# A change to a kernel

A Trainium2 kernel in Tile for eight cores. Each change is traced through the code before it is run; then its result is given, and at the end why.

## The inputs

From the reference program:

~~~python
kernel_name = 'mk_seq_postln_d2_jaxref_r8_fa47ae'
~~~

The reference program's inputs, by name, type and shape, before any split over the cores:

~~~text
L0_attn_hidden_states: bfloat16 [8, 256, 128]
L0_attn_in_proj_w: bfloat16 [512, 128]
L0_attn_conv_w: bfloat16 [256, 32, 4]
L0_attn_conv_b: bfloat16 [256]
L0_attn_ln_g: bfloat16 [256]
L0_attn_ln_b: bfloat16 [256]
L0_attn_fc_w: bfloat16 [128, 256]
L0_attn_fc_b: bfloat16 [128]
L0_attn_cproj_w: bfloat16 [256, 128]
L0_attn_cproj_b: bfloat16 [256]
L0_attn_out_w: bfloat16 [128, 256]
L0_ffn_gate_w: bfloat16 [8, 128]
L0_ffn_w1: bfloat16 [8, 128, 352]
L0_ffn_w2: bfloat16 [8, 352, 128]
L0_ffn_w3: bfloat16 [8, 128, 352]
L1_attn_Wqkv: bfloat16 [128, 384]
L1_attn_bqkv: bfloat16 [384]
L1_attn_Wout: bfloat16 [128, 128]
L1_attn_bout: bfloat16 [128]
L1_attn_omega: bfloat16 [8, 32]
L1_ffn_w1_w: bfloat16 [512, 128]
L1_ffn_w1_s: bfloat16 [512]
L1_ffn_w2_w: bfloat16 [512, 128]
L1_ffn_w2_s: bfloat16 [512]
L1_ffn_h1_w: bfloat16 [512, 512]
L1_ffn_h1_s: bfloat16 [512]
L1_ffn_h2_w: bfloat16 [512, 512]
L1_ffn_h2_s: bfloat16 [512]
L1_ffn_w3_w: bfloat16 [128, 512]
L1_ffn_w3_s: bfloat16 [128]
~~~

## The kernel

This version passes the check below.

~~~python
import ml_dtypes
import concourse.tile as tile
from concourse import bass, mybir
BF = mybir.dt.bfloat16
F32 = mybir.dt.float32
U32 = mybir.dt.uint32
ACTF = mybir.ActivationFunctionType
ALU = mybir.AluOpType
AX = mybir.AxisListType
EPS = 1e-5
ALL = ("core_a", "core_b", "hbm")
QUAD = ("core_a", "core_b")
def input_shard_spec():
    return {
        "L0_attn_hidden_states": (ALL, None, None),
        "L0_ffn_w2": (ALL, None, None),
        "L1_ffn_w1_w": (QUAD, None),
        "L1_ffn_w1_s": (QUAD,),
        "L1_ffn_w2_w": (QUAD, None),
        "L1_ffn_w2_s": (QUAD,),
        "L1_ffn_h1_w": (QUAD, "hbm"),
        "L1_ffn_h1_s": (QUAD,),
        "L1_ffn_h2_w": (QUAD, "hbm"),
        "L1_ffn_h2_s": (QUAD,),
        "L1_ffn_w3_w": (None, QUAD),
    }
def kernel(tc, ins, outs):
    nc = tc.nc
    V, S, G, T, Y = nc.vector, nc.scalar, nc.gpsimd, nc.tensor, nc.sync
    g = lambda n: ins[n][tuple(slice(None) for _ in ins[n].shape)]
    groups = [list(range(8))]
    nosync = lambda: mybir.DependencyInfo(mybir.DependencyClass.NoSync, mybir.DependencyReason.DATA)
    with tc.sbuf_pool(name="sb", bufs=1) as sb, tc.psum_pool(name="pa", bufs=5) as pa, tc.psum_pool(name="pb", bufs=2) as pb, tc.psum_pool(name="pw", bufs=1) as pw, tc.manual_schedule():
        def st(shape, dt=BF, name=None):
            return sb.tile(shape, dt, name=name, tag=name)
        def pA(name):
            return pa.tile([128, 512], F32, name=name, tag="a")
        def pB(name):
            return pb.tile([128, 512], F32, name=name, tag="b")
        def table(name, after):
            return S.preload_act_table_set(name)
        def behind(i, *after):
            return i
        x = st([128, 2, 128], name="x")
        inp = st([128, 4, 128], name="inp")
        cw = st([128, 2, 128], name="cw")
        fcw = st([128, 256], name="fcw")
        oww = st([128, 256], name="oww")
        cpj = st([128, 2, 128], name="cpj")
        gb = st([128, 512], name="gb")
        convb = st([128, 2], name="convb")
        fcb = st([128, 1], name="fcb")
        cpb = st([128, 2], name="cpb")
        gw = st([8, 128], name="gw")
        wE = st([128, 3, 128], name="wE")
        fw = {nm: st([128, n], name="f" + nm) for nm, n in (("h1", 256), ("h2", 256), ("w1", 128), ("w2", 128), ("w3", 128))}
        fs = {nm: st([128, 1], name="s" + nm) for nm in fw}
        w1 = st([128, 8, 352], name="w1")
        w3 = st([128, 8, 352], name="w3")
        wqkv = st([128, 384], name="wqkv")
        wout = st([128, 128], name="wout")
        bout = st([1, 128], name="bout")
        omega = st([8, 32], name="omega")
        ipw = g("L0_attn_in_proj_w")
        Y.dma_start(out=inp[:].rearrange("p (b c) d -> p b c d", b=2), in_=ipw.rearrange("(b p c) d -> p b c d", b=2, c=2))
        Y.dma_start(out=x[:], in_=g("L0_attn_hidden_states")[0].rearrange("(p t) d -> p t d", t=2))
        Y.dma_start(out=cw[:], in_=g("L0_attn_conv_w").rearrange("(c p) i k -> p c (i k)", p=128))
        t0 = table("silu_and_others", [])
        Y.dma_start(out=fcw[:], in_=g("L0_attn_fc_w"))
        Y.dma_start(out=gb[:, 0:256], in_=g("L0_attn_ln_g").unsqueeze(0).to_broadcast([128, 256]))
        w2s = g("L0_ffn_w2")[0]
        Y.dma_start(out=wE[:, 0:2, :], in_=w2s[0:256, :].rearrange("(j p) d -> p j d", p=128))
        Y.dma_start(out=oww[:], in_=g("L0_attn_out_w"))
        Y.dma_start(out=wE[0:96, 2, :], in_=w2s[256:352, :])
        Y.dma_start(out=gw[:], in_=g("L0_ffn_gate_w"))
        Y.dma_start(out=cpj[:], in_=g("L0_attn_cproj_w").rearrange("(c p) h -> p c h", p=128))
        Y.dma_start(out=gb[:, 256:512], in_=g("L0_attn_ln_b").unsqueeze(0).to_broadcast([128, 256]))
        for nm in ("h1", "h2", "w1", "w2", "w3"):
            Y.dma_start(out=fw[nm][:], in_=g("L1_ffn_%s_w" % nm))
        for e in (0, 2, 5):
            n = 2 if e == 0 else 3
            for nm, tl in (("w1", w1), ("w3", w3)):
                Y.dma_start(out=tl[:, e : e + n, :], in_=g("L0_ffn_" + nm)[e : e + n].rearrange("e d h -> d e h"))
        Y.dma_start(out=wqkv[:], in_=g("L1_attn_Wqkv"))
        bv = st([128, 128], name="bv")
        bcol = st([128, 2], name="bcol")
        with nc.allow_non_contiguous_dma(reason="small vectors"):
            Y.dma_start(out=bcol[:], in_=g("L1_attn_bqkv")[0:256].rearrange("(c p) -> p c", p=128))
        wz = st([128, 256], name="wz")
        V.memset(wz[:], 0.0)
        convbd = [st([128, 512], name="convbd%d" % c) for c in range(2)]
        for c in range(2):
            V.memset(convbd[c][:], 0.0)
        ph = st([128, 2, 260], name="ph")
        V.memset(ph[:, :, 0:4], 0.0)
        ones_t = st([128, 128], name="ones_t")
        V.memset(ones_t[:], 1.0)
        ident = st([128, 128], name="ident")
        G.memset(ident[:], 0.0)
        G.affine_select(out=ident[:], in_=ident[:], pattern=[[-1, 128]], compare_op=ALU.not_equal, fill=1.0, base=0, channel_multiplier=1)
        cmat = st([128, 128], name="cmat")
        G.memset(cmat[:], -1.0 / 128)
        G.affine_select(out=cmat[:], in_=cmat[:], pattern=[[-1, 128]], compare_op=ALU.not_equal, fill=127.0 / 128, base=0, channel_multiplier=1)
        identn = st([128, 128], name="identn")
        V.tensor_scalar(out=identn[:], in0=ident[:], scalar1=-1.0 / 256, scalar2=None, op0=ALU.mult)
        on_c = st([128, 1], name="on_c")
        ecol = st([128, 1], name="ecol")
        eps_hi = float(ml_dtypes.bfloat16(EPS))
        G.memset(ecol[:], 0.0)
        G.memset(ecol[0:1, :], eps_hi)
        G.memset(ecol[32:33, :], EPS - eps_hi)
        on_c2 = st([128, 1], name="on_c2")
        nhalf = st([128, 2], F32, name="nhalf")
        epsc = st([128, 1], F32, name="epsc")
        for tl, v_ in ((on_c2, 1.0 / 256), (nhalf, -0.5), (on_c, 1.0 / 128), (epsc, EPS)):
            G.memset(tl[:], v_)
        G.memset(wE[96:128, 2, :], 0.0)
        with nc.allow_non_contiguous_dma(reason="small vectors"):
            G.dma_start(out=convb[:], in_=g("L0_attn_conv_b").rearrange("(c p) -> p c", p=128))
            G.dma_start(out=fcb[:], in_=g("L0_attn_fc_b").rearrange("(p c) -> p c", c=1))
            G.dma_start(out=cpb[:], in_=g("L0_attn_cproj_b").rearrange("(c p) -> p c", p=128))
            G.dma_start(out=omega[:], in_=g("L1_attn_omega"))
            for nm in ("h1", "h2", "w1", "w2", "w3"):
                G.dma_start(out=fs[nm][:], in_=g("L1_ffn_%s_s" % nm).rearrange("(p t) -> p t", t=1))
        iota8 = st([128, 8], F32, name="iota8")
        G.iota(iota8[:], pattern=[[1, 8]], base=0, channel_multiplier=0, allow_small_or_imprecise_dtypes=True)
        sel8 = st([8, 16, 8], name="sel8")
        G.tensor_copy(out=sel8[:], in_=ident[0:8, 0:8].unsqueeze(1).to_broadcast([8, 16, 8]))
        ngbd = st([128, 512], name="ngbd")
        ngb3 = ngbd[:].rearrange("p (h m) -> p h m", h=16)
        kvm = st([128, 4, 8], name="kvm")
        kvk = st([128, 4 * 160], name="kvk")
        ksm = st([128, 4, 4], name="ksm")
        vx = st([128, 2, 4, 64], name="vx")
        ombd = st([128, 512], name="ombd")
        wos = st([128, 1], F32, name="wos")
        woc = st([128, 128], name="woc")
        bos = st([1, 1], F32, name="bos")
        boc = st([128, 128], name="boc")
        oms = st([128, 32], name="oms")
        woj = st([128, 128], name="woj")
        boj = st([1, 128], name="boj")
        dump = pw.tile([128, 512], F32, name="dump", tag="w")
        def warm(n, cols=256):
            for _ in range(n):
                T.matmul(dump[:, 0:cols], lhsT=wz[:, 0:128], rhs=wz[:, 0:cols], start=True, stop=True)
        e2 = st([128, 8, 384], name="e2")
        evf = st([128, 8, 896], name="evf")
        every = st([128, 8, 256], name="every")
        with tc.collective(replica_groups=groups, shared_outs=[e2[:], evf[:], every[:]], sems=6) as cc:
            sem_e, sem_f, *sem_o = cc.sems
            warm(9)
            xT = st([128, 256], name="xT")
            inT = st([128, 512], name="inT")
            cwt = st([128, 2, 4, 32], name="cwt")
            xps = pA("xps")
            ips = [pA("ips"), pA("ips")]
            def transpose_in(b):
                for c in range(2):
                    T.matmul(ips[b][:, c * 128 : c * 128 + 128], lhsT=inp[:, 2 * b + c, :], rhs=ident[:], start=True, stop=True)
            transpose_in(0)
            for t in range(2):
                T.matmul(xps[:, t * 128 : t * 128 + 128], lhsT=x[:, t, :], rhs=ident[:], start=True, stop=True)
            transpose_in(1)
            V.tensor_copy(out=xT[:].rearrange("d (p t) -> d t p", t=2), in_=xps[:, 0:256].rearrange("d (t p) -> d t p", t=2))
            V.transpose(out=cwt[:].rearrange("p c k o -> p (c k) o"), in_=cw[:].rearrange("p c (i k) -> p c k i", k=4))
            for c in range(2):
                for q in range(4):
                    V.tensor_copy(out=convbd[c][32 * q : 32 * q + 32].rearrange("p (k o) -> p k o", k=4)[:, :, 32 * q : 32 * q + 32], in_=cwt[32 * q : 32 * q + 32, c])
            for b in range(2):
                S.copy(out=inT[:, b * 256 : b * 256 + 256].rearrange("d (p c) -> d c p", c=2), in_=ips[b][:, 0:256].rearrange("d (c p) -> d c p", c=2))
            fcg = st([128, 256], name="fcg")
            fmean = st([128, 1], name="fmean")
            fsum = st([128, 2], F32, name="fsum")
            fjunk = st([128, 256], F32, name="fjunk")
            V.scalar_tensor_tensor(out=fcg[:], in0=fcw[:], scalar=1.0, in1=gb[:, 0:256], op0=ALU.mult, op1=ALU.mult, accum_out=fmean[:])
            pp = [pA("pp"), pA("pp")]
            for c in range(2):
                T.matmul(pp[c][:, 0:256], lhsT=inT[:, c * 128 : c * 128 + 128], rhs=xT[:], start=True, stop=True)
            S.copy(out=ph[:, 0, 4:260], in_=pp[0][:, 0:256])
            S.copy(out=ph[:, 1, 4:260], in_=pp[1][:, 0:256])
            gate = pA("gate")
            for c in range(2):
                T.matmul(gate[:, c * 256 : c * 256 + 256], lhsT=inT[:, 256 + c * 128 : 384 + c * 128], rhs=xT[:], start=True, stop=True)
            sg = st([128, 2, 256], name="sg")
            behind(S.activation(out=sg[:].rearrange("a b c -> a (b c)"), in_=gate[:], func=ACTF.Silu), t0)
            wsum = st([128, 3], F32, name="wsum")
            wj = st([128, 128], name="wj")
            def expert_mean(j):
                S.activation(out=wj[:], in_=wE[:, j, :], func=ACTF.Copy, scale=1.0 / 128, accum_out=wsum[:, j : j + 1])
            expert_mean(0)
            expert_mean(1)
            h = st([128, 2, 256], name="h")
            hsq = st([128, 2, 256], name="hsq")
            cv = [pA("cv"), pA("cv")]
            def conv(c):
                for k in range(4):
                    T.matmul(cv[c][:, 0:256], lhsT=convbd[c][:, k * 128 : k * 128 + 128], rhs=ph[:, c, 1 + k : 257 + k], start=(k == 0), stop=(k == 3))
            def conv_out(c):
                V.scalar_tensor_tensor(out=h[:, c, :], in0=cv[c][:, 0:256], scalar=convb[:, c : c + 1], in1=sg[:, c, :], op0=ALU.add, op1=ALU.mult)
                if c == 0:
                    S.activation(out=hsq[:, c, :], in_=h[:, c, :], func=ACTF.Square)
                else:
                    V.tensor_tensor(out=hsq[:, c, :], in0=h[:, c, :], in1=h[:, c, :], op=ALU.mult)
            seen = st([128, 4], name="seen")
            def see(i, a):
                V.tensor_copy(out=seen[:, i : i + 1], in_=a)
            see(0, sg[:, 0, 0:1])
            conv(0)
            conv(1)
            ops = pA("ops")
            for c in range(2):
                T.matmul(ops[:, c * 128 : c * 128 + 128], lhsT=oww[:, c * 128 : c * 128 + 128], rhs=cmat[:], start=True, stop=True)
            fps = pA("fps")
            for c in range(2):
                T.matmul(fps[:, c * 128 : c * 128 + 128], lhsT=fcg[:, c * 128 : c * 128 + 128], rhs=ident[:], start=True, stop=False)
                T.matmul(fps[:, c * 128 : c * 128 + 128], lhsT=fmean[:].to_broadcast([128, 128]), rhs=identn[:], start=False, stop=True)
            owT = st([128, 256], name="owT")
            conv_out(0)
            S.copy(out=owT[:], in_=ops[:, 0:256])
            conv_out(1)
            fcT = st([128, 256], name="fcT")
            wpT = st([128, 128], name="wpT")
            gwT = st([128, 8], name="gwT")
            rc1 = pB("rc1")
            T.matmul(rc1[:, 0:256], lhsT=cmat[:], rhs=xT[:], start=True, stop=False)
            warm(2)
            mp = pA("mp")
            for t in range(2):
                for c in range(2):
                    T.matmul(mp[:, t : t + 1], lhsT=h[:, c, t * 128 : t * 128 + 128], rhs=on_c2[:], start=(c == 0), stop=(c == 1))
            ep = pA("ep")
            for t in range(2):
                for c in range(2):
                    T.matmul(ep[:, t : t + 1], lhsT=hsq[:, c, t * 128 : t * 128 + 128], rhs=on_c2[:], start=(c == 0), stop=(c == 1))
            for c in range(2):
                T.matmul(rc1[:, 0:256], lhsT=owT[:, c * 128 : c * 128 + 128], rhs=h[:, c, :], start=False, stop=False)
            m2 = st([128, 2], F32, name="m2")
            S.activation(out=m2[:], in_=mp[:, 0:2], func=ACTF.Square)
            S.copy(out=fcT[:], in_=fps[:, 0:256])
            ui = st([128, 2], F32, name="ui")
            see(1, m2[:, 0:1])
            V.scalar_tensor_tensor(out=ui[:], in0=ep[:, 0:2], scalar=EPS, in1=m2[:], op0=ALU.add, op1=ALU.subtract)
            ri = st([128, 2], name="ri")
            G.tensor_tensor(out=ri[:], in0=ui[:], in1=nhalf[:], op=ALU.pow)
            zp = pA("zp")
            for c in range(2):
                T.matmul(zp[:, 0:256], lhsT=fcT[:, c * 128 : c * 128 + 128], rhs=h[:, c, :], start=(c == 0), stop=(c == 1))
            zs = st([128, 256], F32, name="zs")
            S.copy(out=zs[:], in_=zp[:, 0:256])
            wpp = pA("wpp")
            for c in range(2):
                T.matmul(wpp[:, 0:128], lhsT=cpj[:, c, :], rhs=owT[:, c * 128 : c * 128 + 128], start=(c == 0), stop=(c == 1))
            bpp = pA("bpp")
            T.matmul(bpp[:, 128:136], lhsT=gw[:], rhs=ident[0:8, 0:8], start=True, stop=True)
            T.matmul(bpp[:, 136:168], lhsT=sel8[:].rearrange("a b c -> a (b c)"), rhs=omega[:], start=True, stop=True)
            S.copy(out=wpT[:], in_=wpp[:, 0:128])
            expert_mean(2)
            S.copy(out=gwT[:], in_=bpp[:, 128:136])
            V.scalar_tensor_tensor(out=fjunk[:], in0=fcw[:], scalar=1.0, in1=gb[:, 256:512], op0=ALU.mult, op1=ALU.mult, accum_out=fsum[:, 1:2])
            b1 = st([128, 1], F32, name="b1")
            V.tensor_tensor(out=b1[:], in0=fsum[:, 1:2], in1=fcb[:], op=ALU.add)
            wEc = st([128, 3, 128], name="wEc")
            G.tensor_tensor(out=wEc[:], in0=wE[:], in1=wsum[:].unsqueeze(2).to_broadcast([128, 3, 128]), op=ALU.subtract)
            cc.remote_dma_broadcast_einops(e2[:], wEc[:].rearrange("p j d -> p (j d)"), remote_sem=sem_e, repeat="R p f -> S p R f")
            dg = {}
            def diagonal(nm):
                dg[nm] = st([128, 128], name="dg" + nm)
                V.tensor_scalar(out=dg[nm][:], in0=(cmat if nm == "w3" else ident)[:], scalar1=fs[nm][:, 0:1], scalar2=None, op0=ALU.mult)
            for nm in ("h1", "h2", "w1"):
                diagonal(nm)
            mineF = st([128, 896], name="mineF")
            tp = [pA("tp"), pB("tp")]
            def transpose_share(names, p):
                col = 0
                for nm, n in names:
                    for k in range(n):
                        T.matmul(p[:, col : col + 128], lhsT=fw[nm][:, k * 128 : k * 128 + 128], rhs=dg[nm][:], start=True, stop=True)
                        col += 128
            def spread(r, name, pool=pA):
                rb = pool(name)
                for t in range(2):
                    T.matmul(rb[:, t * 128 : t * 128 + 128], lhsT=r[:, t : t + 1].to_broadcast([128, 128]), rhs=ident[:], start=True, stop=True)
                return rb
            rbi = spread(ri, "rbi")
            transpose_share((("h1", 2), ("h2", 2)), tp[0])
            for c in range(2):
                T.matmul(rc1[:, 0:256], lhsT=owT[:, c * 128 : c * 128 + 128], rhs=cpb[:, c : c + 1].to_broadcast([128, 256]), start=False, stop=False)
            zr = st([128, 256], F32, name="zr")
            see(2, zs[:, 0:1])
            V.tensor_tensor(out=zr[:], in0=zs[:], in1=rbi[:, 0:256], op=ALU.mult)
            for nm in ("w2", "w3"):
                diagonal(nm)
            S.copy(out=mineF[:, 0:256], in_=tp[0][:, 0:256])
            V.tensor_copy(out=mineF[:, 256:512], in_=tp[0][:, 256:512])
            transpose_share((("w1", 1), ("w2", 1), ("w3", 1)), tp[1])
            warm(1)
            sm = st([128, 256], name="sm")
            S.activation(out=sm[:], in_=zr[:], func=ACTF.Silu, bias=b1[:, 0:1])
            S.activation(out=oms[:], in_=bpp[:, 136:168], func=ACTF.Copy, scale=-2.0)
            table("natural_log_exp_and_others", [])
            T.matmul(rc1[:, 0:256], lhsT=wpT[:], rhs=sm[:], start=False, stop=True)
            warm(2)
            cc.wait_inc(sem_e, 16, acquire=[e2[:]])
            G.memset(ngbd[:], -0.5)
            G.affine_select(out=ngb3, in_=ngb3, pattern=[[-8, 16], [0, 32]], compare_op=ALU.is_ge, fill=0.0, base=0, channel_multiplier=1)
            G.affine_select(out=ngb3, in_=ngb3, pattern=[[8, 16], [0, 32]], compare_op=ALU.is_ge, fill=0.0, base=7, channel_multiplier=-1)
            G.tensor_tensor(out=ombd[:].rearrange("p (h m) -> p h m", h=16), in0=oms[:].unsqueeze(1).to_broadcast([128, 16, 32]), in1=ngb3, op=ALU.mult)
            onem = st([128, 128], name="onem")
            bcf = st([128, 2], F32, name="bcf")
            bk2 = st([128, 1], F32, name="bk2")
            omh, omb = st([128, 512], name="omh"), st([128, 512], name="omb")
            epsv, epsd = st([128, 128], name="epsv"), st([128, 16], name="epsd")
            def epsilon(tl, v_):
                hi = float(ml_dtypes.bfloat16(v_))
                G.memset(tl[:], 0.0)
                G.memset(tl[0:32, :], hi)
                G.memset(tl[32:64, :], v_ - hi)
            def attention_constants():
                G.tensor_copy(out=bcf[:], in_=bcol[:])
                G.tensor_tensor(out=bk2[:], in0=bcf[:, 1:2], in1=bcf[:, 1:2], op=ALU.add)
                G.memset(onem[:], 1.0 / 128)
                epsilon(epsv, 4 * EPS)
            def den_constants():
                G.memset(boc[:], 0.0)
                G.memset(kvm[:], 0.0)
                for q in range(4):
                    G.memset(kvm[32 * q : 32 * q + 32, q, :], 1.0)
                epsilon(epsd, 4e-6)
                G.tensor_tensor(out=omh[:], in0=ngbd[:], in1=bcf[:, 1:2].to_broadcast([128, 512]), op=ALU.mult)
            def late_constants():
                G.tensor_tensor(out=omb[:], in0=omh[:], in1=ombd[:], op=ALU.add)
                G.memset(vx[:], 1.0)
                G.tensor_tensor(out=woc[:], in0=wout[:], in1=wos[:, 0:1].to_broadcast([128, 128]), op=ALU.subtract)
                G.tensor_tensor(out=boc[0:1, :], in0=bout[:], in1=bos[:, 0:1].to_broadcast([1, 128]), op=ALU.subtract)
                G.memset(kvk[:], 0.0)
            half = [slice(0, 128), slice(128, 256)]
            r1b, sq1 = (st([128, 256], name=nm) for nm in ("r1b", "sq1"))
            for X in range(2):
                V.tensor_copy(out=r1b[:, half[X]], in_=rc1[:, half[X]])
            for X in range(2):
                V.tensor_tensor(out=sq1[:, half[X]], in0=r1b[:, half[X]], in1=r1b[:, half[X]], op=ALU.mult)
            lg = pA("lg")
            for X in range(2):
                T.matmul(lg[:, X * 8 : X * 8 + 8], lhsT=r1b[:, half[X]], rhs=gwT[:], start=True, stop=True)
            vp1 = [pA("vp1"), pA("vp1")]
            for X in range(2):
                T.matmul(vp1[X][:, 0:1], lhsT=ones_t[:], rhs=ecol[:], start=True, stop=False)
            for X in range(2):
                T.matmul(vp1[X][:, 0:1], lhsT=sq1[:, half[X]], rhs=on_c[:], start=False, stop=True)
            m8 = st([128, 2, 8], F32, name="m8")
            i8 = st([128, 2, 8], U32, name="i8")
            for t in range(2):
                V.max(out=m8[:, t, :], in_=lg[:, t * 8 : t * 8 + 8])
            pair = lambda nm, shape, dt=F32: [st(shape, dt, name=nm + "%d" % X) for X in range(2)]
            lv1, r1, ex, es, rs, pr = pair("lv1", [128, 1]), pair("r1", [128, 1]), pair("ex", [128, 8]), pair("es", [128, 1]), pair("rs", [128, 1]), pair("pr", [128, 8], BF)
            for X in range(2):
                S.activation(out=lv1[X][:], in_=vp1[X][:, 0:1], func=ACTF.Ln)
            r1c = pair("r1c", [128, 1], BF)
            S.activation(out=r1[0][:], in_=lv1[0][:], func=ACTF.Exp, scale=-0.5)
            S.activation(out=r1[1][:], in_=lv1[1][:], func=ACTF.Exp, scale=-0.5)
            x1 = st([128, 256], name="x1")
            def spread_rstd(X):
                rb1 = pA("rb1")
                T.matmul(rb1[:, 0:128], lhsT=r1c[X][:].to_broadcast([128, 128]), rhs=ident[:], start=True, stop=True)
                return rb1
            warm(5)
            ld1 = st([128, 2, 8], F32, name="ld1")
            for t in range(2):
                V.max_index(out=i8[:, t, :], in_max=m8[:, t, :], in_values=lg[:, t * 8 : t * 8 + 8])
                if t == 0:
                    V.tensor_tensor(out=ld1[:], in0=lg[:, 0:16].rearrange("p (t e) -> p t e", t=2), in1=m8[:, :, 0:1].to_broadcast([128, 2, 8]), op=ALU.subtract)
            for X in range(2):
                S.activation(out=ex[X][:], in_=ld1[:, X, :], func=ACTF.Exp, scale=r1[X][:, 0:1], accum_out=es[X][:])
            table("silu_and_others", [])
            ma, mb = pair("ma", [128, 8]), pair("mb", [128, 8])
            def chosen(m, X, k):
                V.tensor_tensor(out=m[X][:], in0=iota8[:], in1=i8[:, X, k : k + 1].to_broadcast([128, 8]), op=ALU.is_equal)
            def mask(X):
                V.tensor_tensor(out=ma[X][:], in0=ma[X][:], in1=mb[X][:], op=ALU.add)
            chosen(ma, 0, 0)
            chosen(mb, 0, 1)
            V.tensor_copy(out=r1c[0][:], in_=r1[0][:])
            rb1a = spread_rstd(0)
            warm(3)
            mask(0)
            chosen(mb, 1, 1)
            def gates(X):
                V.reciprocal(out=rs[X][:], in_=es[X][:])
            def gate_out(X):
                V.scalar_tensor_tensor(out=pr[X][:], in0=ex[X][:], scalar=rs[X][:, 0:1], in1=ma[X][:], op0=ALU.mult, op1=ALU.mult)
            gates(0)
            chosen(ma, 1, 0)
            gate_out(0)
            V.tensor_tensor(out=x1[:, half[0]], in0=r1b[:, half[0]], in1=rb1a[:, 0:128], op=ALU.mult)
            mask(1)
            V.tensor_copy(out=r1c[1][:], in_=r1[1][:])
            gates(1)
            xs = st([128, 2, 8, 128], name="xs")
            def spread_gates(X, es, sp):
                for i, e in enumerate(es):
                    T.matmul(sp[:, i * 128 : i * 128 + 128], lhsT=pr[X][:, e : e + 1].to_broadcast([128, 128]), rhs=ident[:], start=True, stop=True)
                return sp
            def scale_quad(q, sp):
                X, Q = divmod(q, 2)
                sps = sb.tile([128, 4, 128], BF, name="sps", tag="sps", bufs=3)
                S.copy(out=sps[:].rearrange("p j t -> p (j t)"), in_=sp[:])
                G.tensor_tensor(out=xs[:, X, 4 * Q : 4 * Q + 4, :], in0=sps[:], in1=x1[:, half[X]].unsqueeze(1).to_broadcast([128, 4, 128]), op=ALU.mult)
            def scale(sp, o, e, n):
                V.tensor_tensor(
                    out=xs[:, 0, e : e + n, :],
                    in0=sp[:, o * 128 : o * 128 + n * 128].rearrange("p (j t) -> p j t", j=n),
                    in1=x1[:, half[0]].unsqueeze(1).to_broadcast([128, n, 128]),
                    op=ALU.mult,
                )
            sps = [None] * 4
            pdram = tc.dram_tile([4, 128], BF, name="pdram")
            pspread = st([128, 4, 128], name="pspread")
            sp0 = [spread_gates(0, es_, pA("sp0")) for es_ in ((0,), (1,), (2, 3))]
            sp0.append(spread_gates(0, (4, 5, 6, 7), pB("sp")))
            rb1b = spread_rstd(1)
            scale(sp0[0], 0, 0, 1)
            scale(sp0[1], 0, 1, 1)
            scale(sp0[2], 0, 2, 2)
            gate_out(1)
            with nc.allow_non_contiguous_dma(reason="gate columns"):
                Y.dma_start(out=pdram[:].rearrange("e t -> t e"), in_=pr[1][:, 4:8])
            Y.dma_start(out=pspread[:], in_=pdram[:].unsqueeze(0).to_broadcast([128, 4, 128]))
            Y.dma_start(out=bv[:], in_=g("L1_attn_bqkv")[256:384].unsqueeze(0).to_broadcast([128, 128]))
            Y.dma_start(out=wout[:], in_=g("L1_attn_Wout"))
            Y.dma_start(out=bout[:], in_=g("L1_attn_bout").unsqueeze(0))
            scale(sp0[3], 0, 4, 2)
            V.tensor_tensor(out=x1[:, half[1]], in0=r1b[:, half[1]], in1=rb1b[:, 0:128], op=ALU.mult)
            rc2 = [None, None]
            units = []
            for q in range(4):
                X, Q = divmod(q, 2)
                e = 4 * Q
                units += [(X, ((e, 0), (e, 1), (e + 1, 0), (e + 1, 1))), (X, ((e + 2, 0), (e + 2, 1), (e + 3, 0), (e + 3, 1))), (X, tuple((e + i, 2) for i in range(4)))]
            def up(u):
                X, tl = units[u]
                P = 96 if tl[0][1] == 2 else 128
                hs = sb.tile([128, 512], BF, name="hs", tag="hs", bufs=4)
                hh = sb.tile([128, 512], BF, name="hh", tag="hh", bufs=6)
                def project(p, o, w, ts):
                    for i, (e, j) in enumerate(ts):
                        T.matmul(p[0:P, o + i * 128 : o + i * 128 + 128], lhsT=w[:, e, j * 128 : j * 128 + P], rhs=xs[:, X, e, :], start=True, stop=True)
                if u in (0, 11):
                    parts = [(slice(i * 256, i * 256 + 256), pA("hp")) for i in range(2)]
                    for i, (c, hp) in enumerate(parts):
                        for o, w in ((0, w1), (256, w3)):
                            project(hp, o, w, tl[2 * i : 2 * i + 2])
                    parts = [(c, hp[0:P, 0:256], hp[0:P, 256:512]) for c, hp in parts]
                else:
                    h1 = pA("h1")
                    h3 = pA("h3")
                    project(h1, 0, w1, tl)
                    project(h3, 0, w3, tl)
                    parts = [(slice(0, 512), h1[0:P, :], h3[0:P, :])]
                def gated():
                    for c, a, b in parts:
                        S.activation(out=hs[0:P, c], in_=a, func=ACTF.Silu)
                        V.tensor_tensor(out=hh[0:P, c], in0=hs[0:P, c], in1=b, op=ALU.mult)
                return gated, hh, P
            def down(u, hh, P):
                X, tl = units[u]
                for i, (e, j) in enumerate(tl):
                    T.matmul(rc2[X][:, 0:128], lhsT=e2[0:P, e, j * 128 : j * 128 + 128], rhs=hh[0:P, i * 128 : i * 128 + 128], start=(u % 6 == 0 and i == 0), stop=(u % 6 == 5 and i == 3))
            def residual(X):
                T.matmul(rc2[X][:, 0:128], lhsT=cmat[:], rhs=x1[:, half[X]], start=False, stop=False)
            sq2, rcb2 = (st([128, 256], name=nm) for nm in ("sq2", "rcb2"))
            x2 = st([128, 256], name="x2")
            kT, ksq, qT, qsq = (st([128, 256], name=nm) for nm in ("kT", "ksq", "qT", "qsq"))
            va = st([128, 1], F32, name="va")
            ra = st([128, 1], name="ra")
            def first_rstd():
                T.matmul(dump[:, 0:1], lhsT=sq2[:, half[0]], rhs=on_c[:], start=True, stop=True)
                V.tensor_scalar(out=va[:], in0=dump[:, 0:1], scalar1=EPS, scalar2=None, op0=ALU.add)
                V.tensor_copy(out=rcb2[:, half[0]], in_=rc2[0][:, 0:128])
                G.tensor_tensor(out=ra[:], in0=va[:], in1=nhalf[:, 0:1], op=ALU.pow)
            def first_spread():
                rba = pA("rba")
                T.matmul(rba[:, 0:128], lhsT=ra[:].to_broadcast([128, 128]), rhs=ident[:], start=True, stop=True)
                return rba
            pend = []
            for u in range(12):
                gated, hh, P = up(u)
                if u == 10:
                    first_rstd()
                    late_constants()
                gated()
                pend.append((u, hh, P))
                if u == 0:
                    scale(sp0[3], 2, 6, 2)
                if u == 1:
                    sps[2] = spread_gates(1, (0, 1, 2, 3), dump)
                    S.copy(out=mineF[:, 512:896], in_=tp[1][:, 0:384])
                    rc2[0] = pB("rc2")
                if u == 2:
                    scale_quad(2, sps[2])
                    rc2[1] = pB("rc2")
                if u == 3:
                    attention_constants()
                    G.tensor_tensor(out=xs[:, 1, 4:8, :], in0=pspread[:], in1=x1[:, half[1]].unsqueeze(1).to_broadcast([128, 4, 128]), op=ALU.mult)
                    cc.remote_dma_broadcast_einops(evf[:], mineF[:], remote_sem=sem_f, repeat="R p f -> S p R f")
                    cc.wait_inc(sem_f, 16, acquire=[evf[:]])
                    den_constants()
                if u == 4:
                    residual(0)
                if u == 7:
                    S.activation(out=woj[:], in_=wout[:], func=ACTF.Copy, scale=1.0 / 128, accum_out=wos[:, 0:1])
                if u == 8:
                    S.activation(out=boj[:], in_=bout[:], func=ACTF.Copy, scale=1.0 / 128, accum_out=bos[:, 0:1])
                if u not in (0, 1, 2, 6, 10):
                    down(*pend.pop(0))
                if u == 9:
                    S.activation(out=sq2[:, half[0]], in_=rc2[0][:, 0:128], func=ACTF.Square)
            residual(1)
            for n_, a in enumerate(pend):
                if n_ == len(pend) - 2:
                    rba = first_spread()
                down(*a)
            V.tensor_tensor(out=x2[:, half[0]], in0=rcb2[:, half[0]], in1=rba[:, 0:128], op=ALU.mult)
            table("natural_log_exp_and_others", [])
            heads = lambda a: a.rearrange("p (j d) -> p j d", j=4)
            kf = st([128, 2, 512], name="kf")
            qf = [st([128, 4, 128], name="qf%d" % X) for X in range(2)]
            kfp, qfp = [None] * 2, [None] * 2
            def project_kqv(p, src):
                T.matmul(p[:, 0:128], lhsT=wqkv[:, 128:256], rhs=src, start=True, stop=True)
                T.matmul(p[:, 128:256], lhsT=wqkv[:, 0:128], rhs=src, start=True, stop=True)
                T.matmul(p[:, 256:384], lhsT=src, rhs=wqkv[:, 256:384], start=True, stop=True)
            def k_part(X, lhsT, rhs, first, last):
                T.matmul(kfp[X][:], lhsT=lhsT, rhs=rhs, start=first, stop=last)
            def q_part(X, w, rhs, first, last, js=(0, 1, 2, 3)):
                for j in js:
                    T.matmul(qfp[X][:, j * 128 : j * 128 + 128], lhsT=w[:, j * 128 : j * 128 + 128], rhs=rhs, start=(first and j == 0), stop=(last and j == 3))
            def k_exp(X):
                S.activation(out=kf[:, X, :], in_=kfp[X][:], func=ACTF.Exp)
            def q_exp(X):
                S.activation(out=qf[X][:].rearrange("p j t -> p (j t)"), in_=qfp[X][:], func=ACTF.Exp)
            A, B = half
            kpa, qpa, vb = pA("kpa"), pA("qpa"), pA("vb")
            T.matmul(kpa[:, 0:128], lhsT=wqkv[:, 128:256], rhs=x2[:, A], start=True, stop=True)
            T.matmul(qpa[:, 0:128], lhsT=wqkv[:, 0:128], rhs=x2[:, A], start=True, stop=True)
            T.matmul(dump[:, 0:128], lhsT=x2[:, A], rhs=wqkv[:, 256:384], start=True, stop=True)
            T.matmul(vb[:, 0:128], lhsT=onem[:], rhs=epsv[:], start=True, stop=False)
            kfp[1] = pA("kfp")
            k_part(1, bcol[:, 1:2].to_broadcast([128, 128]), omb[:], True, False)
            S.activation(out=sq2[:, B], in_=rc2[1][:, 0:128], func=ACTF.Square)
            S.activation(out=qT[:, A], in_=qpa[:, 0:128], func=ACTF.Identity, bias=bcf[:, 0:1])
            T.matmul(vb[:, 0:128], lhsT=onem[:], rhs=sq2[:, B], start=False, stop=True)
            V.tensor_scalar(out=kT[:, A], in0=kpa[:, 0:128], scalar1=bcf[:, 1:2], scalar2=None, op0=ALU.add)
            V.tensor_copy(out=rcb2[:, B], in_=rc2[1][:, 0:128])
            V.tensor_tensor(out=ksq[:, A], in0=kT[:, A], in1=kT[:, A], op=ALU.mult)
            V.tensor_tensor(out=qsq[:, A], in0=qT[:, A], in1=qT[:, A], op=ALU.mult)
            lvb = st([128, 128], F32, name="lvb")
            rbb = st([128, 128], name="rbb")
            S.activation(out=lvb[:], in_=vb[:, 0:128], func=ACTF.Ln)
            S.activation(out=rbb[:], in_=lvb[:], func=ACTF.Exp, scale=-0.5)
            V.tensor_tensor(out=vx[:, 0, :, 0:32], in0=heads(dump[:, 0:128]), in1=heads(bv[:]), op=ALU.add)
            kfp[0] = pA("kfp")
            k_part(0, kT[:, A], ombd[:], True, False)
            kpb, qvb = pA("kpb"), pA("qvb")
            T.matmul(kpb[:, 0:128], lhsT=wqkv[:, 128:256], rhs=rcb2[:, B], start=True, stop=True)
            T.matmul(qvb[:, 0:128], lhsT=wqkv[:, 0:128], rhs=rcb2[:, B], start=True, stop=True)
            T.matmul(qvb[:, 128:256], lhsT=rcb2[:, B], rhs=wqkv[:, 256:384], start=True, stop=True)
            k_part(0, ksq[:, A], ngbd[:], False, True)
            k_exp(0)
            qfp[0] = pA("qfp")
            q_part(0, ombd, qT[:, A], True, False)
            q_part(0, ngbd, qsq[:, A], False, True)
            k0, q0 = (st([128, 128], name=nm) for nm in ("k0", "q0"))
            V.tensor_tensor(out=k0[:], in0=kpb[:, 0:128], in1=rbb[:], op=ALU.mult)
            V.tensor_tensor(out=x2[:, B], in0=rcb2[:, B], in1=rbb[:], op=ALU.mult)
            V.scalar_tensor_tensor(out=ksq[:, B], in0=k0[:], scalar=bk2[:, 0:1], in1=k0[:], op0=ALU.add, op1=ALU.mult)
            V.tensor_tensor(out=q0[:], in0=qvb[:, 0:128], in1=rbb[:], op=ALU.mult)
            k_part(1, k0[:], ombd[:], False, False)
            T.matmul(dump[:, 0:1], lhsT=rbb[:], rhs=on_c[:], start=True, stop=True)
            k_part(1, ksq[:, B], ngbd[:], False, True)
            kvp = pA("kvp")
            def kv_part(t):
                for j in range(4):
                    T.matmul(kvp[:, j * 64 : j * 64 + 64], lhsT=kf[:, t, j * 128 : j * 128 + 128], rhs=vx[:, t, j, :], start=(t == 0 and j == 0), stop=(t == 1 and j == 3))
            kv_part(0)
            V.tensor_scalar(out=qT[:, B], in0=q0[:], scalar1=bcf[:, 0:1], scalar2=None, op0=ALU.add)
            V.tensor_tensor(out=qsq[:, B], in0=qT[:, B], in1=qT[:, B], op=ALU.mult)
            V.scalar_tensor_tensor(out=vx[:, 1, :, 0:32], in0=heads(qvb[:, 128:256]), scalar=dump[:, 0:1], in1=heads(bv[:]), op0=ALU.mult, op1=ALU.add)
            qfp[1] = pA("qfp")
            q_part(1, ombd, qT[:, B], True, False)
            q_part(1, ngbd, qsq[:, B], False, True)
            q_exp(0)
            k_exp(1)
            q_exp(1)
            rc3 = [pB("rc3"), pB("rc3")]
            kv_part(1)
            kvp4 = kvp[:, 0:256].rearrange("p (j c d) -> p j c d", j=4, c=2)
            V.tensor_tensor(out=ksm[:], in0=kvp4[:, :, 1, 0:4], in1=kvm[:, :, 0].unsqueeze(1).to_broadcast([128, 4, 4]), op=ALU.mult)
            V.tensor_tensor(
                out=kvk[:].rearrange("p (j s) -> p j s", s=160)[:, :, 0:32],
                in0=kvp4[:, :, 0, :],
                in1=kvm[:].rearrange("p a b -> p (a b)").unsqueeze(1).to_broadcast([128, 4, 32]),
                op=ALU.mult,
            )
            for X in range(2):
                T.matmul(rc3[X][:, 0:128], lhsT=cmat[:], rhs=x2[:, half[X]], start=True, stop=False)
                T.matmul(rc3[X][:, 0:128], lhsT=boc[:], rhs=ones_t[:], start=False, stop=False)
            denp = [pA("denp"), pA("denp")]
            for X in range(2):
                T.matmul(denp[X][:, 0:16], lhsT=onem[:], rhs=epsd[:], start=True, stop=False)
            for X in range(2):
                for j in range(4):
                    T.matmul(denp[X][:, 4 * j : 4 * j + 4], lhsT=qf[X][:, j, :], rhs=ksm[:, j, :], start=False, stop=(j == 3))
            nump = [pA("nump"), pA("nump")]
            for X in range(2):
                for j in range(4):
                    T.matmul(nump[X][:, 0:128], lhsT=kvk[:, j * 128 : j * 128 + 128], rhs=qf[X][:, j, :], start=(j == 0), stop=(j == 3))
            tiles = lambda nm, shape, dt=BF: [st(shape, dt, name=nm + "%d" % X) for X in range(2)]
            ld, rd, num, at = tiles("ld", [128, 16], F32), tiles("rd", [128, 16, 8]), tiles("num", [128, 128], F32), tiles("at", [128, 128])
            sq3, rcb3 = tiles("sq3", [128, 128]), tiles("rcb3", [128, 128])
            x3 = st([128, 256], name="x3")
            lv3, r3 = tiles("lv3", [128, 1], F32), tiles("r3", [128, 1])
            for X in range(2):
                S.activation(out=ld[X][:], in_=denp[X][:, 0:16], func=ACTF.Ln)
            for X in range(2):
                S.activation(out=rd[X][:], in_=ld[X][:].unsqueeze(2).to_broadcast([128, 16, 8]), func=ACTF.Exp, scale=-1.0)
            for X in range(2):
                V.tensor_copy(out=num[X][:], in_=nump[X][:, 0:128])
            rsp = [None] * 2
            for X in range(2):
                rsp[X] = pA("rsp")
                T.matmul(rsp[X][:, 0:128], lhsT=rd[X][:].rearrange("p h d -> p (h d)"), rhs=ident[:], start=True, stop=True)
                V.tensor_tensor(out=at[X][:], in0=num[X][:], in1=rsp[X][:, 0:128], op=ALU.mult)
            warm(2)
            for X in range(2):
                T.matmul(rc3[X][:, 0:128], lhsT=woc[:], rhs=at[X][:], start=False, stop=True)
                S.activation(out=sq3[X][:], in_=rc3[X][:, 0:128], func=ACTF.Square)
                V.tensor_copy(out=rcb3[X][:], in_=rc3[X][:, 0:128])
            warm(2)
            vp3 = [pA("vp3"), pA("vp3")]
            for X in range(2):
                T.matmul(vp3[X][:, 0:1], lhsT=ones_t[:], rhs=ecol[:], start=True, stop=False)
            for X in range(2):
                T.matmul(vp3[X][:, 0:1], lhsT=sq3[X][:], rhs=on_c[:], start=False, stop=True)
                S.activation(out=lv3[X][:], in_=vp3[X][:, 0:1], func=ACTF.Ln)
            warm(3)
            rb3 = [None] * 2
            for X in range(2):
                S.activation(out=r3[X][:], in_=lv3[X][:], func=ACTF.Exp, scale=-0.5)
                rb3[X] = pA("rb3")
                T.matmul(rb3[X][:, 0:128], lhsT=r3[X][:, 0:1].to_broadcast([128, 128]), rhs=ident[:], start=True, stop=True)
                V.tensor_tensor(out=x3[:, 128 * X : 128 * X + 128], in0=rcb3[X][:], in1=rb3[X][:, 0:128], op=ALU.mult)
            t4 = table("silu_and_others", [])
            warm(3)
            hw = lambda n, t, k: evf[:, 2 * t + k // 2, (0 if n == 0 else 256) + (k % 2) * 128 : (0 if n == 0 else 256) + (k % 2) * 128 + 128]
            hcur = st([128, 4, 256], name="hcur")
            for j in range(4):
                uu = pA("uu")
                for o, w in ((0, 512), (256, 640)):
                    T.matmul(uu[:, o : o + 256], lhsT=evf[:, 2 * j, w : w + 128], rhs=x3[:], start=True, stop=True)
                us = sb.tile([128, 256], BF, name="us", tag="us", bufs=4)
                usi = S.activation(out=us[:], in_=uu[:, 0:256], func=ACTF.Silu)
                for c in half if j == 0 else (slice(0, 256),):
                    V.tensor_tensor(out=hcur[:, j, c], in0=us[:, c], in1=uu[:, 256 + c.start : 256 + c.stop], op=ALU.mult)
            t5 = table("gelu_and_others", [usi])
            rc4 = [pB("rc4"), None]
            def residual4(t):
                T.matmul(rc4[t][:, 0:128], lhsT=x3[:, t::2], rhs=cmat[:], start=True, stop=False)
            residual4(0)
            warm(1)
            for n in range(2):
                hn = st([128, 4, 256], name="h%do" % n)
                if n == 0:
                    hp = [pA("hp"), pB("hp"), dump, pA("hp")]
                else:
                    rc4[1] = pA("rc4")
                    hp = [pA("hp") for _ in range(4)]
                def acc(o, k, a=0, b=256):
                    T.matmul(hp[o][:, a:b], lhsT=hw(n, o, k), rhs=hcur[:, k, a:b], start=(k == 0 and a == 0), stop=(k == 3))
                for os_ in ((0, 1, 2, 3),) if n == 0 else ((0, 1), (2, 3)):
                    for k, a, b in ((0, 0, 128), (0, 128, 256), (1, 0, 256)) if n == 0 else ((0, 0, 256), (1, 0, 256)):
                        for o in os_:
                            acc(o, k, a, b)
                for o in range(4):
                    acc(o, 2)
                    acc(o, 3)
                    S.activation(out=hn[:, o, :], in_=hp[o][:, 0:256], func=ACTF.Gelu)
                if n == 1:
                    residual4(1)
                hcur = hn
            t6 = table("natural_log_exp_and_others", [])
            for k0 in (0, 1, 2, 3):
                for t in range(2):
                    for k in (k0,):
                        T.matmul(rc4[t][:, 0:128], lhsT=hcur[:, k, t::2], rhs=evf[:, 2 * k, 768:896], start=False, stop=(k == 3))
            st6 = st([128, 2, 6], F32, name="st6")
            mv = st([128, 2, 2], F32, name="mv")
            for t in range(2):
                V.bn_stats(out=st6[:, t, :], in_=rc4[t][:, 0:128])
            for t in range(2):
                V.bn_aggr(out=mv[:, t, :], in_=st6[:, t, :])
            l4 = st([128, 2], F32, name="l4")
            ve = st([128, 2], F32, name="ve")
            V.tensor_scalar(out=ve[:], in0=mv[:, :, 1], scalar1=EPS, scalar2=None, op0=ALU.add)
            S.activation(out=l4[:], in_=ve[:], func=ACTF.Ln)
            r4 = st([128, 2], F32, name="r4")
            S.activation(out=r4[:], in_=l4[:], func=ACTF.Exp, scale=-0.5)
            mine = st([128, 256], name="mine")
            V.tensor_scalar(out=mine[:, 0:128], in0=rc4[0][:, 0:128], scalar1=r4[:, 0:1], scalar2=None, op0=ALU.mult)
            S.activation(out=mine[:, 128:256], in_=rc4[1][:, 0:128], func=ACTF.Copy, scale=r4[:, 1:2])
            parts = ((0, 32), (32, 64), (64, 96), (96, 128))
            for q, (a, b) in enumerate(parts):
                cc.remote_dma_broadcast_einops(every[a:b, :, :], mine[a:b, :], remote_sem=sem_o[q], repeat="R p f -> S p R f")
            for q, (a, b) in enumerate(parts):
                cc.wait_inc(sem_o[q], 16, acquire=[every[a:b, :, :]])
        ov = outs[0].rearrange("r (p t) d -> p r (t d)", t=2)
        for q, (a, b) in enumerate(parts):
            (Y, S)[q % 2].dma_start(out=ov[a:b], in_=every[a:b, :, :])
~~~

## The check

Each version is built for the chip and then run in the instruction-level simulator with its race detector on. The run must end, and the outputs must be finite and agree with the reference within bounds. A version can fail by a data race, a semaphore race, a deadlock, NaN or inf, wrong values, a read of memory that it has not written, or a refusal by the build. The simulator fills memory that was never written with NaN and refuses most reads of bytes that still belong to an earlier tile. Tile gives a tile its slot at its first write; tiles of one tag take their slots in the order in which the code first writes them, while other ready work may be reordered; a deadlock over slots is found when the kernel is built.

## Change 1, to the kernel above

~~~diff
--- before.py
+++ after.py
@@ -616,16 +616,14 @@
                 for j in range(4):
                     T.matmul(nump[X][:, 0:128], lhsT=kvk[:, j * 128 : j * 128 + 128], rhs=qf[X][:, j, :], start=(j == 0), stop=(j == 3))
             tiles = lambda nm, shape, dt=BF: [st(shape, dt, name=nm + "%d" % X) for X in range(2)]
-            ld, rd, num, at = tiles("ld", [128, 16], F32), tiles("rd", [128, 16, 8]), tiles("num", [128, 128], F32), tiles("at", [128, 128])
+            rd, num, at = tiles("rd", [128, 16, 8]), tiles("num", [128, 128], F32), tiles("at", [128, 128])
             sq3, rcb3 = tiles("sq3", [128, 128]), tiles("rcb3", [128, 128])
             x3 = st([128, 256], name="x3")
             lv3, r3 = tiles("lv3", [128, 1], F32), tiles("r3", [128, 1])
             for X in range(2):
-                S.activation(out=ld[X][:], in_=denp[X][:, 0:16], func=ACTF.Ln)
-            for X in range(2):
-                S.activation(out=rd[X][:], in_=ld[X][:].unsqueeze(2).to_broadcast([128, 16, 8]), func=ACTF.Exp, scale=-1.0)
-            for X in range(2):
-                V.tensor_copy(out=num[X][:], in_=nump[X][:, 0:128])
+                V.reciprocal(out=rd[X][:], in_=denp[X][:, 0:16].unsqueeze(2).to_broadcast([128, 16, 8]))
+            V.tensor_copy(out=num[0][:], in_=nump[0][:, 0:128])
+            S.copy(out=num[1][:], in_=nump[1][:, 0:128])
             rsp = [None] * 2
             for X in range(2):
                 rsp[X] = pA("rsp")
~~~

### Trace

1. The hunk alters four things.
 - The `ld` pair (two [128,16] F32 SBUF tiles) goes.
 - Two `S.activation` Ln and two Exp calls are replaced by `V.reciprocal(out=rd[X][:], in_=denp[X][:, 0:16].unsqueeze(2).to_broadcast([128, 16, 8]))`, reading the PSUM tiles `denp[0]`, `denp[1]` (tag "a") and writing `rd[X]` in BF.
 - `num[0]` stays a vector copy from `nump[0]`.
 - `num[1]` becomes `S.copy` from `nump[1]`.
 
 No semaphore, pool, tag or index otherwise moves.

2. Names. The left side is now `rd, num, at` and the right side has three `tiles(...)` calls, so the unpacking matches. Does anything still read `ld`? The later text uses `rd`, `num`, `at`, and `ld1` is a separate earlier tile; the two readers of `ld[X]` are both deleted. No dangling name remains.

3. Formula. Before: `ld = Ln(den)`, then `Exp(-1.0 * ld)`, which is 1/den. After: 1/den directly. The broadcast gives element (h, d) the value 1/den[h], h 0..15, d 0..7. The consumer `lhsT=rd[X][:].rearrange("p h d -> p (h d)")` sees the same 128 columns. The result is still rounded to bf16 on write, so accuracy is no worse than through the two table functions.

4. Is every `denp` column written before the read? `T.matmul(denp[X][:, 0:16], lhsT=onem[:], rhs=epsd[:], start=True, stop=False)` writes all 16 columns on 128 partitions. Then for j=0 columns 0:4, a middle j=2 columns 8:12 and j=3 columns 12:16 accumulate. The start covers the whole bank, and each X has its own bank. A read of 0:16 stays inside.

5. Can den be zero? `epsd` holds a bf16 high part of 4e-6 on rows 0..31 and the remainder on rows 32..63; averaged with 1/128 over 32 rows each, this adds about 1e-6. The other terms are products of Exp outputs, the `vx` ones column and a 0/1 mask, so they are nonnegative. The reciprocal is at most about 1e6, finite in bf16. No inf arises here.

6. Operand legality. Vector may read PSUM, with at most one tensor input from there; reciprocal has one. A step of 0 on the last dim is an element step along the partition, and dim 0 still steps one row. The output is bf16 into SBUF, so the 4-byte PSUM write rule does not apply. Is bf16 output of a reciprocal refused as low precision? It is not an accumulation; the kernel writes bf16 from other vector arithmetic, such as `V.scalar_tensor_tensor(out=pr[X][:], ...)`. The Trainium skill does not say anything special for reciprocal's output dtype, so a little doubt is left.

7. `S.copy(out=num[1][:], in_=nump[1][:, 0:128])`: Scalar reads PSUM and writes F32 SBUF [128,128], shapes equal. The active set is `natural_log_exp_and_others`; the Trainium skill's ScalarE page says copy sits in every set. Later Ln and Exp for `lv3` and `r3` still find that set.

8. Bank conflict. `V.tensor_copy` reads `nump[0]` while Scalar reads `nump[1]`; are they one bank? Each pA tile is [128,512] F32, 2048 bytes, exactly one bank, and both are live, so the banks differ. `denp[0]` and `denp[1]` are read only by Vector. TensorE writes to them precede the reads by Tile's tracked dependencies.

9. Slots of tag "a", five. Order near here: `kvp`, `qfp[1]`, `denp` twice, `nump` twice, then `rsp` twice. `nump[1]` takes the slot of `kvp` or another tile already finished; `rsp[0]` can use `qfp[1]`'s, freed by `q_exp(1)`; `rsp[1]` can use `denp[0]`'s, freed by the first reciprocal. That reciprocal depends only on `denp[0]` matmuls, which precede `rsp[1]` on TensorE. `vp3` can use the slots of `denp[1]` and `nump[0]`, freed by Vector before `at`. No cycle appears.

10. Queue order for waits. Scalar: `q_exp(1)`, `S.copy` of `num[1]`, then `sq3[0]`. Vector: reciprocal 0, reciprocal 1, `num[0]`, `at[0]`, `at[1]`. `at[1]` reads `num[1]` from Scalar and `rsp[1]` from TensorE; the copy waits only on `nump[1]` matmuls, which precede `rsp[0]`. `sq3[0]` waits on `at[0]`, after the copy in Scalar order. All forward. The cross-engine dependence of `num[1]` is tracked as for `us` in `hcur`.

11. Space: `ld` removed, nothing added, so SBUF shrinks.

12. Weighing: the riskiest new access is the broadcast PSUM read by the reciprocal with bf16 output; the `denp` matmul with `epsd` over 0:16 closes its contents, and the single-input rule closes its legality. The forecast is a pass.

Verdict before the run: it passes the check (chance of passing: 89 in 100).

### Result

The version was refused by the build.

~~~text
ValueError: Not accumulating in float32! This might be a precision bug. Fix or silence `with nc.allow_low_precision(reason=...):`
~~~

## Why change 1 failed

Another version passed the same check. Against the failing version:

~~~diff
--- before.py
+++ after.py
@@ -620,8 +620,9 @@
             sq3, rcb3 = tiles("sq3", [128, 128]), tiles("rcb3", [128, 128])
             x3 = st([128, 256], name="x3")
             lv3, r3 = tiles("lv3", [128, 1], F32), tiles("r3", [128, 1])
-            for X in range(2):
-                V.reciprocal(out=rd[X][:], in_=denp[X][:, 0:16].unsqueeze(2).to_broadcast([128, 16, 8]))
+            with nc.allow_low_precision(reason="each reciprocal is rounded once, on output"):
+                for X in range(2):
+                    V.reciprocal(out=rd[X][:], in_=denp[X][:, 0:16].unsqueeze(2).to_broadcast([128, 16, 8]))
             V.tensor_copy(out=num[0][:], in_=nump[0][:, 0:128])
             S.copy(out=num[1][:], in_=nump[1][:, 0:128])
             rsp = [None] * 2
~~~

The builder's precision check stopped the kernel, and its message says "Not accumulating in float32!". The line is `V.reciprocal(out=rd[X][:], in_=denp[X][:, 0:16].unsqueeze(2).to_broadcast([128, 16, 8]))`; the message does not name it. `rd` comes from `tiles("rd", [128, 16, 8])`, whose default dtype is `BF`, so the reciprocal writes bf16 outside any `nc.allow_low_precision` block. The repair alters nothing but that: it wraps the same two calls in `nc.allow_low_precision(...)`, and the build then accepts them, which pins the blame.

The rule comes from the message, together with the repair. Nothing is summed in this instruction: each output is one reciprocal rounded once to bf16. The wrapper therefore silences the check and does not alter the arithmetic. The earlier path rounded to bf16 as well, when `S.activation` with Exp wrote `rd`, and that was accepted. In the passing kernel the other reciprocal, `V.reciprocal(out=rs[X][:], in_=es[X][:])`, writes `rs`, which `pair` makes F32 by default, so it did not meet the check.

On a chip. The build refuses this version, so no program exists and nothing reaches a chip.

The trace in hindsight. Step 6 went wrong. It asked the deciding question, "Is bf16 output of a reciprocal refused as low precision?", and closed it with "It is not an accumulation", citing the bf16 output of `V.scalar_tensor_tensor(out=pr[X][:], ...)`. It assumed that the check follows the arithmetic and treats every vector instruction alike. The better comparison was the kernel's own reciprocal: `rs` is F32 by the default of `pair`, while `rd` is BF by the default of `tiles`, so no printed bf16 reciprocal had been built.

Step 12 carried the slip forward: the single-input rule for PSUM limits tensor inputs, so it did not close the legality of the bf16 output.

To carry over. When a change moves a computation to `V.reciprocal`, check the output tile's dtype, its default included: a bf16 output needs `nc.allow_low_precision` here, although other vector instructions in the kernel write bf16 without it.
